# Graph neural network forward pass with an adjacency matrix built on chip

A Trainium2 kernel in raw Bass, and a series of changes to it. Each change is traced through the code, then its result is given.

The build phase finds edge ranges by counting, gathers edge pairs with gpsimd indirect transfers, and has the Vector engine turn them into one-hot tables that the Tensor engine multiplies into PSUM. The resulting adjacency matrix is packed to fp8 and stored in m["adj"] as 25 stages, while a parallel chain sums edge attributes into m["ea_sum"]. The layers phase runs the passes p over 13 column blocks. The first RB = 3 blocks stay in m["Ares"], whose bytes build also uses for work buffers, and the others pass through the two-slot Aring. Each engine has its own stream and semaphores order them, and a flag computed from edge counts selects a slow path that recomputes everything.

## The inputs

The reference program's inputs, by name, type and shape:

~~~text
x: float32 [6250, 64]
src: int32 [200000]
dst: int32 [200000]
edge_attr_16: float32 [200000, 16]
L0_gnn_W_l1: float32 [128, 64]
L0_gnn_b_l1: float32 [128]
L0_gnn_W_r1: float32 [128, 64]
L0_gnn_W_l2: float32 [64, 128]
L0_gnn_b_l2: float32 [64]
L0_gnn_W_r2: float32 [64, 128]
L1_gnn_W0: float32 [64, 144]
L1_gnn_b0: float32 [64]
L1_gnn_W1: float32 [64, 144]
L1_gnn_b1: float32 [64]
L1_gnn_W2: float32 [64, 144]
L1_gnn_b2: float32 [64]
L1_gnn_g0: float32 [64]
L1_gnn_be0: float32 [64]
L1_gnn_g1: float32 [64]
L1_gnn_be1: float32 [64]
~~~

## The kernel

This version passes the check below. Parts that the changes do not touch are left out, as marked.

~~~python
import math
from contextlib import ExitStack
import concourse.bass as bass
from concourse import mybir
N = 6250
E = 200000
NT = 49
NP = NT * 128
SW = 256
NST = 25
LASTW = NP - 24 * SW
TAIL = N - 48 * 128
LO = 2048.0
CS = 2.0 ** -9
EPS = 1e-5
Z = 4.5
NB = 13
RB = 3
def upto(d):
    return E * math.sqrt(min(d, N) / N)
def most(n):
    return n + Z * math.sqrt(n)
# ... lines 23 to 44 left out
BANK = 32
WINDOWS = [w for a in range(0, NP, BANK) for w in cut(a, a + BANK)]
SLOT = [(x // 4, j, qa, width, j == 0, j == len(w) - 1) for x, y, w in WINDOWS for j, (qa, width) in enumerate(w)]
NS = len(SLOT)
TS = -(-NS // 128)
HS = 64
NH = -(-NS // HS)
NBK = NP // BANK
RING = 5
LAST_OF = [max(k for k in range(NS) if SLOT[k][2] // 8 == b) for b in range(NBK)]
ORDER = []
PLACE = {}
SEGS = []
# ... lines 58 to 70 left out
QW = max(_at for _, _at in SEGS)
RW = 448
NR = -(-E // RW)
EP = 216064
PD = 32
NPW = NP // PD
PJ = [max(1, math.ceil(most(upto(PD * (w + 1)) - upto(PD * w)) / 128)) for w in range(NPW)]
PSLOT = [(w, j) for w in range(NPW) for j in range(PJ[w])]
NPS = len(PSLOT)
CH = 32
NCH = -(-NPS // CH)
PT = -(-NPW // 128)
PIECES = []
# ... lines 84 to 91 left out
LANDED = [sum(16 * len(PIECES[c]) for c in range(i % 3, i + 1, 3)) for i in range(NCH)]
CHUNKS = [range(max(0, h - 1) * NCH // (NH - 1), h * NCH // (NH - 1)) for h in range(NH)]
f32, f16, f8, i32, i16, u8, u16 = (mybir.dt.float32, mybir.dt.float16, mybir.dt.float8e4, mybir.dt.int32,
                                   mybir.dt.int16, mybir.dt.uint8, mybir.dt.uint16)
ALU = mybir.AluOpType
ACT = mybir.ActivationFunctionType
AX = mybir.AxisListType
ROUNDS = [(1, (0, 3)), (1, (6, 9)), (1, (12,)), (2, (1, 4)), (2, (7, 10)), (3, (2, 5)), (3, (8, 11))]
CHECKED = [(p, b) for p, blocks in ROUNDS for b in blocks]
FOLD = [(0, 13), (13, 25), (25, 37), (37, 49)]
def stage_width(s):
    return SW if s < NST - 1 else LASTW
def blk(b):
    return 512 if b < NB - 1 else LASTW
def scratch(x):
    return x[:].rearrange("p a b -> p (a b)").bitcast(f32).rearrange("p (a b) -> p a b", b=64)
def gnn(nc, ins, out):
    ctx = ExitStack()
    with ctx:
        def sb(name, shape, dt=f32):
            return ctx.enter_context(nc.sbuf_tensor(name, shape, dt))
        def sem(name):
            return ctx.enter_context(nc.semaphore(name))
        m = {
            "adj": nc.dram_tensor("adj", [NST, 128, NT * SW], f8, kind="Internal").ap(),
            "ea_sum": nc.dram_tensor("ea_sum", [33, NP], f32, kind="Internal").ap(),
            "y_d": nc.dram_tensor("y_d", [NP, 64], f32, kind="Internal").ap(),
            "agg": nc.dram_tensor("agg", [64, NB * 512], f32, kind="Internal").ap(),
            "rc_d": nc.dram_tensor("rc_d", [NP], f32, kind="Internal").ap(),
            "starts": nc.dram_tensor("starts", [PT * 128], i32, kind="Internal").ap(),
# ... lines 122 to 144 left out
def build(nc, ins, m):
    ctx = ExitStack()
    with ctx:
        def sb(name, shape, dt=f32):
            return ctx.enter_context(nc.sbuf_tensor(name, shape, dt))
        def ps(name, shape, dt=f32):
            return ctx.enter_context(nc.psum_tensor(name, shape, dt))
        def sem(name):
            return ctx.enter_context(nc.semaphore(name))
# ... lines 154 to 168 left out
        L = within(0, [128, TS + PT], f32)
# ... lines 170 to 174 left out
        G = within(0, [128, 4, RW], i32)
# ... lines 176 to 182 left out
        H = within(1, [128, 2, 26, 128], u16)
        D = within(1, [128, 4, 128], u16)
        Dv = within(1, [128, 2, 4, 128], u16)
        At = within(1, [128, 2, 128, 8, 2], u16)
        A = within(2, [128, 8, 128], u16)
        B = within(2, [128, 8, 128], u16)
# ... lines 189 to 202 left out
        PW = [ps(f"PW{i}", [128, 512]) for i in range(RING)]
        PT_ = ps("PT", [128, 2, 128])
        PA = [ps(f"PA{i}", [128, 512]) for i in range(2)]
# ... lines 206 to 238 left out
        SEQ = [0, 1, *range(TS, TS + PT), *range(2, TS)]
        NTH = {t: i for i, t in enumerate(SEQ)}
# ... lines 241 to 250 left out
        def _(sp):
            sp.dma_start(ends[:], ins["ends"].broadcast_to([128, NR])).then_inc(s_ends, 16)
            sp.dma_start(ww[:], ins["c_ww"]).then_inc(s_ends, 16)
            sp.dma_start(off[:], ins["c_off"]).then_inc(s_con, 16)
            sp.dma_start(nb[:], ins["c_nb"]).then_inc(s_con, 16)
            sp.dma_start(m["ident"][:], ins["c_id"]).then_inc(s_id, 16)
            sp.dma_start(io[:], ins["c_io"].rearrange("p (a b) -> p a b", b=16)).then_inc(s_con, 16)
            sp.dma_start(m["R"][:], ins["x"].rearrange("(t p) f -> p t f", p=128)).then_inc(s_x, 16)
            sp.dma_start(iop[:], ins["c_iop"].rearrange("p (a b) -> p a b", b=CH)).then_inc(s_con, 16)
            sp.dma_start(pb[:], ins["c_pb"].broadcast_to([128, NPS])).then_inc(s_con, 16)
            for name in ("sel", "istk", "scl", "wl1", "wr1", "w2", "b1", "gb"):
                sp.dma_start(m[name][:], ins["c_" + name]).then_inc(s_w, 16)
            sp.dma_start(m["b2"][:], ins["c_b2"].broadcast_to([128, 64])).then_inc(s_w, 16)
            for i in range(3):
                sp.dma_start(m["ws"][i][:], ins[f"c_ws{i}"]).then_inc(s_w, 16)
                sp.dma_start(m["wc"][i][:], ins[f"c_wc{i}"]).then_inc(s_w, 16)
            sp.wait_ge(s_sti, NTH[TS + PT - 1] + 1)
            with nc.allow_non_contiguous_dma(reason="small table"):
                sp.dma_start(m["starts"].rearrange("(t p) -> p t", p=128), wsti[:]).then_inc(s_psd, 16)
            sp.wait_ge(s_psd, 16)
            sp.dma_start(startr[:], m["starts"][0:NPW].rearrange("(o a) -> o a", o=1)).then_inc(s_str, 16)
            sp.wait_ge(s_str, 16)
            for c in range(NCH):
                if c >= 3:
                    sp.wait_ge(s_lo, c - 2)
                for w, j0, j1, i in PIECES[c]:
                    v = sp.value_load(startr[0:1, w:w + 1], min_val=0, max_val=E)
                    src = ins["erow"][bass.ds(v, 128 * PJ[w]), :].rearrange("(p j) f -> p j f", j=PJ[w])
                    sp.dma_start(eaf[:, c % 3, i:i + j1 - j0, :], src[:, j0:j1, :]).then_inc(s_el[c % 3], 16)
            for b in range(RB):
                if b == 0:
                    sp.wait_ge(s_sm, TS)
                    sp.wait_ge(s_lo, NCH)
                if b == 1:
                    sp.wait_ge(s_oh, NH)
                if b == 2:
                    sp.wait_ge(s_tr, TS)
                    sp.wait_ge(s_pp, NCH)
                    sp.wait_ge(s_eo[0], 16 * 13)
                    sp.wait_ge(s_eo[1], 16 * 12)
                for h in range(2):
                    sp.wait_ge(s_st[h], 16 * (b + 1))
                    sp.dma_start(m["Ares"][:, b, h, :], m["adj"][2 * b + h]).then_inc(m["s_res"][b], 16)
        @block.gpsimd
        def _(g):
            def first(t):
                i = NTH[t]
                g.wait_ge(s_L, i + 1)
                if i >= 4:
                    g.wait_ge(s_sti, i - 3)
                nc.gpsimd.indirect_dma_start(
                    out=G[:, i % 4, :], out_offset=None, in_=ins["dst"][0:NR * RW].rearrange("(a b) -> a b", b=RW),
                    in_offset=bass.IndirectOffsetOnAxis(ap=Li[:, t:t + 1], axis=0)).then_inc(s_G[i % 4], 16)
            def second(t):
                g.wait_ge(s_sti, NTH[t] + 1)
                if t >= 4:
                    g.wait_ge(s_nat, t - 3)
                nc.gpsimd.indirect_dma_start(
                    out=rows[:, t % 4].rearrange("p a b -> p (a b)"), out_offset=None, in_=ins["pairs"],
                    in_offset=bass.IndirectOffsetOnAxis(ap=sti[:, t:t + 1], axis=0)).then_inc(s_rows[t % 4], 16)
            def keep(st):
                n = NT * (SW if st < NST - 1 else LASTW)
                g.wait_ge(s_un, st + 1)
                g.dma_start(m["adj"][st, :, 0:n].bitcast(u8), stage[st % 2][:, 0:n // 2].bitcast(u8)).then_inc(s_st[st % 2], 16)
            for t in SEQ[0:4]:
                first(t)
            second(0)
            second(1)
            first(2)
            nc.gpsimd.memset(ea_flat[:], 1.0).then_inc(s_ones, 1)
            first(3)
            second(2)
            first(4)
            second(3)
            for h in range(NH + 2):
                if h % 2 and h // 2 + 5 < TS:
                    first(h // 2 + 5)
                if h % 2 and h // 2 + 4 < TS:
                    second(h // 2 + 4)
                for st in unpacked_after(h) if h <= NH else []:
                    keep(st)
                if h >= 1 and h <= NH:
                    for st in sums_after(h - 1):
                        n = SW if st < NST - 1 else LASTW
                        g.wait_ge(s_eas, st + 1)
                        g.dma_start(m["ea_sum"][:, st * SW:st * SW + n], eas[:, st % 2, 0:n]).then_inc(s_eo[st % 2], 16)
        @block.vector
        def _(v):
            count = [0]
            def tick(instr):
                count[0] += 1
                instr.then_inc(s_own, 1)
                return count[0]
            def own(instr):
                v.wait_ge(s_own, tick(instr))
            def first(t):
                own(nc.vector.tensor_scalar(jk[:, 0:NR], ends[:], ww[:, t:t + 1], None, ALU.is_lt, ALU.add,
                                            accum_out=L[:, t:t + 1]))
                nc.vector.tensor_copy(Li[:, t:t + 1], L[:, t:t + 1]).then_inc(s_L, 1)
                if t < TS:
                    own(nc.vector.tensor_scalar(Lo[:, t:t + 1], L[:, t:t + 1], float(RW), off[:, t:t + 1], ALU.mult,
                                                ALU.add))
                else:
                    own(nc.vector.tensor_single_scalar(Lo[:, t:t + 1], L[:, t:t + 1], float(RW), ALU.mult))
            def second(t):
                i = NTH[t]
                v.wait_ge(s_G[i % 4], 16 * (i // 4 + 1))
                own(nc.vector.tensor_scalar(jk[:], G[:, i % 4, :], ww[:, t:t + 1], None, ALU.is_lt, ALU.add,
                                            accum_out=c2[:, t:t + 1]))
                at = sti[:, t:t + 1] if t < TS else wsti[:, t - TS:t - TS + 1]
                nc.vector.tensor_tensor(at, Lo[:, t:t + 1], c2[:, t:t + 1], ALU.add).then_inc(s_sti, 1)
            def digits(t):
                v.wait_ge(s_tab, t + 1)
                if t:
                    v.wait_ge(s_sm, t)
                node, src, d = vs[:, t % 3, 0, :], vs[:, t % 3, 1, :], dig[:]
                op = nc.vector.tensor_scalar
                op(d[:, 0], src, 0x70, None, ALU.bitwise_and)
                op(d[:, 1], src, 0x0E, None, ALU.bitwise_and)
                op(d[:, 2], src, 0x1F00, None, ALU.bitwise_and)
                op(d[:, 3], node, -4, None, ALU.bitwise_and)
                op(d[:, 4], node, 4, 0x20, ALU.logical_shift_left, ALU.bitwise_and)
                op(d[:, 5], node, 6, 0x40, ALU.logical_shift_left, ALU.bitwise_and)
                op(d[:, 6], src, 3, 8, ALU.logical_shift_left, ALU.bitwise_and)
                op(d[:, 7], src, 4, 8, ALU.logical_shift_right, ALU.bitwise_and).then_inc(s_dig, 1)
                v.wait_ge(s_dig, 2 * t + 1)
                tt = nc.vector.tensor_tensor
                own(tt(d[:, 4:6], d[:, 4:6], base[:], ALU.bitwise_or))
                tt(d[:, 4:6], d[:, 4:6], d[:, 6:8], ALU.logical_shift_left).then_inc(s_dig, 1)
            def onehot(to, n, first_, table):
                shape = [128, n, 8, 16]
                return nc.vector.tensor_tensor(
                    to.rearrange("p v (g s) -> p v g s", s=16),
                    io[:, first_:first_ + n, :].rearrange("p v (o s) -> p v o s", o=1).broadcast_to(shape),
                    table.rearrange("p (o g s) -> p o g s", o=1, s=16).broadcast_to(shape), ALU.is_equal)
            def valued(to, of, n, table):
                return nc.vector.tensor_tensor(
                    to, of, table.bitcast(u16).rearrange("p (o s) -> p o s", o=1).broadcast_to([128, n, 128]), ALU.mult)
            def small(t):
                v.wait_ge(s_dig, 2 * t + 2)
                if t:
                    v.wait_ge(s_tr, t)
                d, w = dig[:], wide(t)
                onehot(B[:], 8, 8, d[:, 1])
# ... lines 395 to 398 left out
                valued(Bv[:], B[:], 8, d[:, 4])
                valued(Dv[:, t % 2, 0:w], D[:, 0:w], w, d[:, 5]).then_inc(s_sm, 1)
            def outer(to, a, b, na, nb_, n):
                return nc.vector.tensor_tensor(
# ... lines 403 to 405 left out
            def large(h):
# ... lines 407 to 409 left out
                if h % 2 == 0:
                    v.wait_ge(s_tr, t + 1)
                    v.wait_ge(s_sm, t + 1)
                shape = [128, HS, 8, 4, 2]
                nc.vector.tensor_tensor(
# ... lines 415 to 418 left out
                for i, n, w, o in SEGS[h][0]:
                    last = outer(key[:, h % 2, o:o + 26 * w * n], Dv[:, t % 2, 0:w, at + i:at + i + n],
                                 H[:, t % 2, :, at + i:at + i + n], w, 26, n)
                last.then_inc(s_oh, 1)
            def unpack(st):
                n = SW if st < NST - 1 else LASTW
                v.wait_ge(s_wev, min(NBK, 8 * st + 8))
                if st >= 2:
                    v.wait_ge(s_st[st % 2], 16 * (st // 2))
                if st == 0:
                    v.wait_ge(s_xl, 1)
# ... lines 430 to 434 left out
            def attributes(c):
# ... lines 436 to 438 left out
                if c >= 4:
                    v.wait_ge(s_pp, c - 3)
                own(nc.vector.tensor_tensor(vd[:, c % 2, 0:n], eaf[:, c % 3, 0:n, 16].bitcast(i32),
                                            pb[:, c * CH:c * CH + n], ALU.subtract))
# ... lines 443 to 446 left out
                nc.vector.scalar_tensor_tensor(ea16[:, r, 0:n, 16:32], ea16[:, r, 0:n, 0:16], -LO, eax[:, c % 2, 0:n, :],
                                               ALU.mult, ALU.add).then_inc(s_lo, 1)
            nc.vector.memset(base[:, 0], 0x40)
            nc.vector.memset(base[:, 1], 0x08)
# ... lines 451 to 466 left out
            for h in range(NH):
# ... lines 468 to 471 left out
                if h == 0:
                    v.wait_ge(s_xh, 1)
                    nc.vector.tensor_tensor(scratch(m["Xop"][1]), m["R"][:], m["Xop"][0][:, :, 0:64],
                                            ALU.subtract).then_inc(s_xd, 1)
                if h % 2 and t + 2 < TS:
                    digits(t + 2)
                if h % 2 and t + 5 < TS:
                    first(t + 5)
                if h % 2 and t + 4 < TS:
                    second(t + 4)
                for st in unpacked_after(h):
                    unpack(st)
                for c in CHUNKS[h]:
                    attributes(c)
            for st in unpacked_after(NH):
                unpack(st)
            v.wait_ge(s_w, 16 * 15)
            nc.vector.tensor_scalar(m["wl1"][:], m["wl1"][:], m["scl"][:, 0:1], None, ALU.mult)
            for i in range(3):
                nc.vector.tensor_scalar(m["ws"][i][:], m["ws"][i][:], m["scl"][:, 0:1], None, ALU.mult)
                nc.vector.tensor_scalar(m["wc"][i][:], m["wc"][i][:], m["scl"][0:97, 1:2], None, ALU.mult)
        @block.tensor
        def _(pe):
            def turn(t):
                pe.wait_ge(s_nat, t + 1)
                if t >= 1:
                    pe.wait_ge(s_tab, t)
                for i in range(2):
                    last = nc.tensor.transpose(PT_[:, i, :], nat[:, t % 2, i, :], m["ident"][:])
                last.then_inc(s_tp, 1)
            pe.wait_ge(s_id, 16)
            turn(0)
            turn(1)
            turn(2)
            begun = -1
            for h in range(NH):
                if h % 2 == 0 and h // 2 + 3 < TS:
                    turn(h // 2 + 3)
                pe.wait_ge(s_oh, h + 1)
                for k in range(h * HS, min(NS, h * HS + HS)):
                    _, _, qa, w, start, stop = SLOT[k]
# ... lines 513 to 531 left out
                for c in CHUNKS[h]:
                    pe.wait_ge(s_lo, c + 1)
                    n = min(CH, NPS - c * CH)
                    for i in range(n):
# ... lines 536 to 539 left out
                        last = nc.tensor.matmul(PA[st % 2][:, w % 8 * PD:w % 8 * PD + PD],
                                                ea_flat[:, c % 4, i * 33:i * 33 + 128], ohd[:, c % 4, :, i],
                                                start=j == 0, stop=j == PJ[w] - 1)
                    last.then_inc(s_pp, 1)
        @block.scalar
        def _(act):
# ... lines 546 to 556 left out
            def across(t):
                act.wait_ge(s_sm, t + 1)
                if t >= 2:
                    act.wait_ge(s_oh, 2 * (t - 1))
                nc.scalar.copy(At[:, t % 2], A[:].rearrange("p i (s o) -> p s i o", o=1).broadcast_to([128, 128, 8, 2]))
                nc.scalar.copy(Bt[:, t % 2], Bv[:].rearrange("p j s -> p s j")).then_inc(s_tr, 1)
            def high(c):
                n = min(CH, NPS - c * CH)
                r = c % 4
                act.wait_ge(s_el[c % 3], LANDED[c])
                if c >= 4:
                    act.wait_ge(s_pp, c - 3)
                if c >= 2:
                    act.wait_ge(s_lo, c - 1)
                nc.scalar.copy(ea16[:, r, 0:n, 0:16], eaf[:, c % 3, 0:n, 0:16])
                nc.scalar.mul(eax[:, c % 2, 0:n, :], eaf[:, c % 3, 0:n, 0:16], LO).then_inc(s_hi, 1)
# ... lines 573 to 581 left out
            def sums(st):
                n = SW if st < NST - 1 else LASTW
                act.wait_ge(s_pp, pa_end[st] + 1)
                if st >= 2:
                    act.wait_ge(s_eo[st % 2], 16 * (st // 2))
                nc.scalar.copy(eas[:, st % 2, 0:n], PA[st % 2][0:33, 0:n]).then_inc(s_eas, 1)
            act.wait_ge(s_con, 16 * 5)
# ... lines 589 to 617 left out
def layers(nc, ins, m, out):
    ctx = ExitStack()
    with ctx:
        def sb(name, shape, dt=f32):
            return ctx.enter_context(nc.sbuf_tensor(name, shape, dt))
        def ps(name, shape, dt=f32):
            return ctx.enter_context(nc.psum_tensor(name, shape, dt))
        def sem(name):
            return ctx.enter_context(nc.semaphore(name))
# ... lines 627 to 705 left out
            def _(sp):
                wrong = sp.value_load(m["flag"][0:1, 0:1], min_val=0, max_val=1)
                with sp.If(wrong == 1):
                    for k, part in enumerate(slow):
                        part.run_sync(sp)
                        meet(sp, k)
            @block.gpsimd
            def _(g):
                wrong = g.value_load(m["flag"][0:1, 0:1], min_val=0, max_val=1)
                with g.If(wrong == 1):
                    for k, part in enumerate(slow):
                        part.run_gpsimd(g)
                        meet(g, k)
            @block.vector
            def _(v):
                wrong = v.value_load(m["flag"][0:1, 0:1], min_val=0, max_val=1)
                with v.If(wrong == 1):
                    for k, part in enumerate(slow):
                        part.run_vector(v)
                        meet(v, k)
            @block.tensor
            def _(pe):
                wrong = pe.value_load(m["flag"][0:1, 0:1], min_val=0, max_val=1)
                with pe.If(wrong == 1):
                    for k, part in enumerate(slow):
                        part.run_tensor(pe)
                        meet(pe, k)
            @block.scalar
            def _(act):
                wrong = act.value_load(m["flag"][0:1, 0:1], min_val=0, max_val=1)
                with act.If(wrong == 1):
                    for k, part in enumerate(slow):
                        part.run_scalar(act)
                        meet(act, k)
class Stage:
# ... lines 741 to 751 left out
    def scalar(self, f):
        self.run_scalar = f
def restart(nc, ins, m, t, used):
    clear, load = Stage(), Stage()
    @clear.gpsimd
    def _(g):
        g.dma_reset()
        for one in used:
            g.sem_clear(one)
    @load.sync
    def _(sp):
        sp.dma_start(m["R"][:], ins["x"].rearrange("(t p) f -> p t f", p=128)).then_inc(t["s_again"], 16)
    @load.vector
    def _(v):
        v.wait_ge(t["s_again"], 16)
        nc.vector.tensor_tensor(m["R"][:], m["R"][:],
                                m["b2"][:].rearrange("p (o f) -> p o f", o=1).broadcast_to([128, NT, 64]), ALU.add)
    return clear, load
def general(nc, ins, m, t, p, sem, block):
# ... lines 771 to 793 left out
    def _(sp):
        sp.dma_start(gio, ins["c_iotaf"]).then_inc(s_y0, 16)
        if p >= 1:
            sp.wait_ge(s_y, 1)
            sp.dma_start(m["y_d"].rearrange("(t p) f -> p t f", p=128), scratch(m["Xop"][(p + 1) % 2])).then_inc(s_yd, 16)
        for half in halves:
            with sp.Fori(0, nch) as c:
                sp.wait_ge(s_free, 1).then_inc(s_free, -1)
                e = bass.ds(c * 128, 128)
                sp.dma_start(gi[:], ins["src"][e].rearrange("(p o) -> p o", o=1)).then_inc(s_idx, 16)
                sp.dma_start(gd[:], ins["dst"][e].rearrange("(p o) -> p o", o=1)).then_inc(s_idx, 16)
                if p < 0:
                    sp.dma_start(msg[:, 0:16], ins["ea"][e, :]).then_inc(s_idx, 16)
            for b in half:
                sp.wait_ge(s_e, b + 1)
                if p < 0:
                    sp.dma_start(m["ea_sum"][0:16, b * 512:b * 512 + blk(b)],
                                 goh[0:16, 0:blk(b)]).then_inc(s_ed, 16)
                    sp.dma_start(m["ea_sum"][32:33, b * 512:b * 512 + blk(b)],
                                 goh[16:17, 0:blk(b)]).then_inc(s_ed, 16)
                    sp.dma_start(m["ea_sum"][16:32, b * 512:b * 512 + blk(b)],
                                 t["rc"][0:16, 1, 0:blk(b)]).then_inc(s_ed, 16)
                    sp.wait_ge(s_ed, 48 * (b + 1))
                else:
                    sp.dma_start(m["agg"][:, b * 512:b * 512 + blk(b)], goh[0:64, 0:blk(b)]).then_inc(s_ed, 16)
                    sp.wait_ge(s_ed, 16 * (b + 1))
    @block.gpsimd
    def _(g):
        if p >= 1:
            g.wait_ge(s_yd, 16)
        src = ins["x"] if p <= 0 else m["y_d"]
        for half in halves:
            with g.Fori(0, nch):
                if p < 0:
                    g.wait_ge(s_idx, 48).then_inc(s_idx, -48)
                    nc.gpsimd.memset(msg[:, 16:17], 1.0).then_inc(s_msg, 1)
                else:
                    g.wait_ge(s_idx, 32).then_inc(s_idx, -32)
                    nc.gpsimd.indirect_dma_start(
                        out=msg[:], out_offset=None, in_=src,
                        in_offset=bass.IndirectOffsetOnAxis(ap=gi[:, 0:1], axis=0)).then_inc(s_gat, 16)
                    g.wait_ge(s_gat, 16)
                    g.dma_reset()
                    g.sem_clear(s_gat)
                    g.sem_inc(s_msg, 1)
    @block.vector
    def _(v):
        if p >= 1:
            X = m["Xop"][p % 2]
            nc.vector.scalar_tensor_tensor(scratch(m["Xop"][(p + 1) % 2]), X[:, :, 64:128], 1 / LO,
                                           X[:, :, 0:64], ALU.mult, ALU.add).then_inc(s_y, 1)
        nc.vector.memset(goh, 0.0)
        nc.vector.memset(t["rc"][:, 1, :], 0.0)
        nc.vector.memset(msg[:], 0.0).then_inc(s_k, 1)
        v.wait_ge(s_y0, 16)
        for h, half in enumerate(halves):
# ... lines 850 to 852 left out
            with v.Fori(0, nch):
# ... lines 854 to 856 left out
                for b in half:
                    v.wait_ge(s_go, 1).then_inc(s_go, -1)
                    nc.vector.tensor_scalar(goh, gio, gf[:, 0:1], -512.0 * b, ALU.subtract,
                                            ALU.is_equal).then_inc(s_oh, 1)
                v.wait_ge(s_go, 1)
                v.sem_inc(s_free, 1)
# ... lines 863 to 866 left out
            for i, b in enumerate(half):
# ... lines 868 to 880 left out
                elif p >= 2:
                    nc.vector.tensor_tensor(goh[0:64, 0:n], flat[i][:, 0:n],
                                            m["F"][0:64, b * 512:b * 512 + n], ALU.add).then_inc(s_e, 1)
                else:
                    nc.vector.tensor_copy(goh[0:rows, 0:n], flat[i][:, 0:n]).then_inc(s_e, 1)
# ... lines 886 to 889 left out
    def _(pe):
        pe.wait_ge(s_k, 1)
        for h, half in enumerate(halves):
            if h:
                pe.wait_ge(s_zz, 2)
            for i, b in enumerate(half):
                last = nc.tensor.matmul(flat[i], msg[:, 0:rows], goh, start=True, stop=False)
            last.then_inc(s_k2, 1)
            with pe.Fori(0, nch):
                for i, b in enumerate(half):
                    pe.wait_ge(s_oh, 1).then_inc(s_oh, -1)
                    nc.tensor.matmul(flat[i], msg[:, 0:rows], goh, start=False,
                                     stop=False).then_inc(s_go, 1)
            pe.wait_ge(s_zz, 2 * h + 1)
            for i, b in enumerate(half):
                last = nc.tensor.matmul(flat[i], msg[:, 0:rows], goh, start=False, stop=True)
            last.then_inc(s_z, 1)
            if p in (0, 1):
                pe.wait_ge(t["s_ea"], 16)
                for b in half:
                    pe.wait_ge(s_k, 1 + 3 * b)
                    n = blk(b)
                    nc.tensor.matmul(t["PB"][:, 0:n], m["sel"][64:97, 0:64],
                                     m["F"][64:97, b * 512:b * 512 + n], start=True,
                                     stop=True).then_inc(s_rc, 1)
def setup(nc, ins, m, t, past, block):
    s_bp = t["s_bp"]
    slow = type(block) is Stage
    @block.gpsimd
    def _(g):
        if slow:
            g.dma_reset()
            for used in past():
                g.sem_clear(used)
        else:
            for i in range(2):
                g.wait_ge(m["s_st"][i], 16 * (13 - i))
                g.wait_ge(m["s_eo"][i], 16 * (13 - i))
    @block.sync
    def _(sp):
        if not slow:
            for i in range(2):
                sp.wait_ge(m["s_eo"][i], 16 * (13 - i))
        sp.dma_start(t["cnt"][:], m["ea_sum"][32, 0:NP].rearrange("(p c) -> p c", p=16)).then_inc(t["s_cl"], 16)
        sp.dma_start(m["F"][0:64, :], ins["xT"]).then_inc(t["s_xt"], 16)
        if not slow:
            for b in range(2):
                for h in range(2):
                    if b == 1 and h == 0:
                        sp.wait_ge(m["s_st"][1], 16 * 12)
                    sp.dma_start(t["Aring"][:, b, h, :],
                                 m["adj"][2 * (RB + b) + h]).then_inc(t["s_ar"][b][h], 16)
        sp.dma_start(m["F"][64:97, 0:NP], m["ea_sum"][:, 0:NP]).then_inc(t["s_ea"], 16)
    @block.tensor
    def _(pe):
        for i in range(3):
            last = nc.tensor.matmul(t["PB"][:, i:i + 1], m["wc"][i][64:97, :], m["scl"][64:97, 2:3], start=True,
                                    stop=True)
        last.then_inc(s_bp, 1)
    @block.scalar
    def _(act):
        act.wait_ge(s_bp, 1)
        nc.scalar.copy(t["bag"][:, 4:7], t["PB"][:, 0:3])
# ... lines 953 to 964 left out
def propagate(nc, m, t, p, sem, out, past, block):
    F, R, Xop, Xnew = m["F"], m["R"], m["Xop"][p % 2], m["Xop"][(p + 1) % 2]
    S, rc, hT, dd, sq, stt = (t[k] for k in ("S", "rc", "hT", "dd", "sq", "st"))
    PM, PC, PH, PG = t["PM"], t["PC"], t["PH"], t["PG"]
# ... lines 969 to 991 left out
    def tiles(b):
        return (4, 128) if b < NB - 1 else (1, 128)
    def ring(b):
        i = (NB - RB) * p + b - RB
        return i % 2, i // 2 + 1
    @block.sync
    def _(sp):
        def factors(b):
            n, c = blk(b), b * 512
            if b >= 2:
                sp.wait_ge(s_r, b - 1)
            src = (m["rc_d"] if p <= 1 else m["ea_sum"][32, :])[c:c + n].rearrange("(o n) -> o n", o=1)
            rows = 128 if p <= 1 else 64
            sp.dma_start(rc[0:rows, b % 2, 0:n], src.broadcast_to([rows, n])).then_inc(s_c[b % 2], 16)
        if p == 0:
            sp.wait_ge(t["s_cr"], 3)
            sp.dma_start(m["rc_d"].rearrange("(p c) -> p c", p=16), t["cnt"][:]).then_inc(t["s_cd"], 16)
            sp.wait_ge(t["s_cd"], 16)
        factors(0)
        factors(1)
        for b in range(RB):
            factors(b + 2)
        for b in range(RB, NB):
            if b + 2 < NB:
                factors(b + 2)
            nxt = b + 2 if b + 2 < NB else b + 2 - (NB - RB)
            if slow or b + 2 >= NB and p == 4:
                continue
            i = ring(b)[0]
            sp.wait_ge(t["s_mm"], mm0 + b + 1)
            if (p, b) in CHECKED:
                sp.wait_ge(t["s_ck"], CHECKED.index((p, b)) + 1)
            if p == 0 and not slow and nxt >= NB - 2:
                sp.wait_ge(m["s_st"][0], 16 * 13)
            for h in range(2 if nxt < NB - 1 else 1):
                n = stage_width(2 * nxt + h)
                sp.dma_start(t["Aring"][:, i, h, 0:NT * n], m["adj"][2 * nxt + h, :, 0:NT * n]).then_inc(
                    t["s_ar"][i][h], 16)
    @block.gpsimd
    def _(g):
        if past():
            g.dma_reset()
            for used in past():
                g.sem_clear(used)
        def hand_over(b):
            n = blk(b)
            if b >= 2:
                g.wait_ge(s_g if p == 1 else s_h, b - 1)
            nc.gpsimd.memset(S[64:128, b % 2, 0:n], 0.0).then_inc(s_t1, 1)
            g.dma_start(S[0:64, b % 2, 0:n], m["agg"][:, b * 512:b * 512 + n]).then_inc(s_t2, 16)
            g.wait_ge(s_t1, b + 1)
            g.wait_ge(s_t2, 16 * (b + 1))
            g.sem_inc(s_ok, 1)
        def write(b):
            g.wait_ge(s_gd, b + 1)
            if b < NB - 1:
                g.dma_start(out[b * 512:(b + 1) * 512, :].rearrange("(j q) f -> q j f", q=128),
                            dd[:, b % 2]).then_inc(s_o[b % 2], 16)
            else:
                g.dma_start(out[b * 512:N, :], dd[0:TAIL, b % 2, 0]).then_inc(s_o[b % 2], 16)
        for b in range(NB + 3):
            if b < NB and slow:
                hand_over(b)
            if p == 4 and b >= 3:
                write(b - 3)
        if p == 4:
            g.wait_ge(s_o[0], 16 * 7)
            g.wait_ge(s_o[1], 16 * 6)
    def landed(engine, b):
        if b < RB:
            engine.wait_ge(m["s_res"][b], 32)
            return t["Ares"][:, b]
        i, k = ring(b)
        engine.wait_ge(t["s_ar"][i][0], 16 * k)
        if b < NB - 1:
            lag = sum(1 for z in range(p) if ((NB - RB) * z + NB - 1 - RB) % 2 == i)
            engine.wait_ge(t["s_ar"][i][1], 16 * (k - lag))
        return t["Aring"][:, i]
    @block.tensor
# ... lines 1071 to 1160 left out
    def _(v):
        k = [0]
        s_own = sem("own")
        def own(instr):
            k[0] += 1
            instr.then_inc(s_own, 1)
            v.wait_ge(s_own, k[0])
        def norm(b, P, n, final):
# ... lines 1169 to 1177 left out
            own(nc.vector.tensor_tensor(q, d, d, ALU.mult))
            nc.vector.tensor_reduce(s[:, 2, 0:n], q, AX.X, ALU.add).then_inc(s_a, 1)
            v.wait_ge(s_a2, b + 1)
            own(nc.vector.reciprocal(s[:, 1, 0:n], s[:, 3, 0:n]))
# ... lines 1182 to 1186 left out
        def sums(b):
# ... lines 1188 to 1198 left out
            else:
# ... lines 1200 to 1207 left out
                if p >= 2:
                    last = nc.vector.tensor_tensor(to[0:64], to[0:64], F[0:64, c:c + n], ALU.add)
                last.then_inc(s_S, 1)
            v.wait_ge(s_S, b + 1)
            if p <= 1:
                v.sem_inc(s_r, 1)
            else:
                nc.vector.scalar_tensor_tensor(F[0:64, c:c + n], rc[0:64, b % 2, 0:n], 1.0, F[0:64, c:c + n],
                                               ALU.add, ALU.mult).then_inc(s_r, 1)
        def check(b):
            if slow or (p, b) not in CHECKED:
                return
            a = landed(v, b)
            r = next(i for i, (q, blocks) in enumerate(ROUNDS) if q == p and b in blocks)
            new = b == ROUNDS[r][1][0]
            if new and r:
                v.wait_ge(t["s_rd"], 4 * r)
            for s in range(2 if b < NB - 1 else 1):
                n = stage_width(2 * b + s) // 4
                of = a[:, s, 0:NT * 4 * n].bitcast(u16).rearrange("p (h z q) -> p h z q", h=NT, z=2)
                to = t["acc"].rearrange("p (h z q) -> p h z q", h=13, z=2)[:, :, :, 0:n]
                for h0, h1 in FOLD:
                    if new and s == 0 and h0 == 0:
                        if n < 64:
                            own(nc.vector.memset(t["acc"], 0))
                        own(nc.vector.tensor_copy(to, of[:, h0:h1]))
                    else:
                        own(nc.vector.tensor_tensor(to[:, 0:h1 - h0], to[:, 0:h1 - h0], of[:, h0:h1], ALU.add))
            v.sem_inc(t["s_ck"], 1)
        def tell(i):
            fl = t["fl"]
            if i == 4:
                v.wait_ge(t["s_rd"], 4 * len(ROUNDS))
                nc.vector.tensor_reduce(t["dsum"][:, 7, :], t["dsum"][:, 0:7, :].rearrange("p r i -> p i r"), AX.X,
                                        ALU.add).then_inc(s_tot, 1)
            if i == 8:
                v.wait_ge(s_told, 1)
                own(nc.vector.tensor_copy(fl[:, 0:8], PC[0:1, 0:8]))
                own(nc.vector.tensor_tensor(fl[:, 8:12], fl[:, 0:4], fl[:, 4:8], ALU.is_equal))
                own(nc.vector.tensor_reduce(fl[:, 12:13], fl[:, 4:8], AX.X, ALU.add))
                own(nc.vector.tensor_single_scalar(fl[:, 12:13], fl[:, 12:13], float(E), ALU.is_equal))
                own(nc.vector.tensor_reduce(fl[:, 13:14], fl[:, 8:13], AX.X, ALU.min))
                own(nc.vector.tensor_single_scalar(m["flag"][:, 0:1], fl[:, 13:14], 0.5, ALU.is_lt))
        def rest(b):
            n, P = tiles(b)
            c = slice(4 * b, 4 * b + n)
            pg = PG[b % 2][0:P, 0:n]
            def split(x):
                own(nc.vector.tensor_copy(Xnew[0:P, c, 0:64], x))
                low = sq[0:P, b % 2, 0:n, :]
                own(nc.vector.tensor_tensor(low, x, Xnew[0:P, c, 0:64], ALU.subtract))
                nc.vector.tensor_single_scalar(Xnew[0:P, c, 64:128], low, LO, ALU.mult).then_inc(s_x, 1)
            if p == 0:
                v.wait_ge(s_g, b + 1)
                if b == 0 and not slow:
                    v.wait_ge(m["s_st"][0], 16 * 13)
                nc.vector.tensor_tensor(R[0:P, c, :], pg[:, :, 64:128], R[0:P, c, :], ALU.add)
                split(pg[:, :, 0:64])
                v.sem_inc(s_gd, 1)
            elif p == 1:
                v.wait_ge(s_g, b + 1)
                nc.vector.tensor_tensor(R[0:P, c, :], pg[:, :, 0:64], R[0:P, c, :], ALU.add).then_inc(s_v, 1)
                v.wait_ge(s_v, b + 1)
                norm(b, P, n, False).then_inc(s_gd, 1)
                v.wait_ge(s_gd, b + 1)
                split(R[0:P, c, :])
            elif p in (2, 3):
                v.wait_ge(s_hr, b + 1)
                w = blk(b) if b < NB - 1 else TAIL
                nc.vector.bn_stats(t["bst"][:, b, :], F[0:64, b * 512:b * 512 + w]).then_inc(s_v, 1)
            else:
                v.wait_ge(s_g, b + 1)
                nc.vector.tensor_tensor(R[0:P, c, :], pg[:, :, 0:64], R[0:P, c, :], ALU.add).then_inc(s_v, 1)
                v.wait_ge(s_v, b + 1)
                norm(b, P, n, True).then_inc(s_gd, 1)
        if p == 0:
            cnt, s_cr = t["cnt"], t["s_cr"]
            if not slow:
                own(nc.vector.tensor_tensor(R[:], R[:],
                                            m["b2"][:].rearrange("p (o f) -> p o f", o=1).broadcast_to([128, NT, 64]),
                                            ALU.add))
            v.wait_ge(t["s_cl"], 16)
            if not slow:
                own(nc.vector.tensor_reduce(t["csum"][:], cnt[:].rearrange("p (c i) -> p i c", i=4), AX.X, ALU.add))
            nc.vector.tensor_single_scalar(cnt[:], cnt[:], 1.0, ALU.max).then_inc(s_cr, 1)
            v.wait_ge(s_cr, 1)
            nc.vector.reciprocal(cnt[:], cnt[:]).then_inc(s_cr, 1)
            v.wait_ge(s_cr, 2)
            nc.vector.tensor_single_scalar(cnt[:], cnt[:], 1 / CS, ALU.mult).then_inc(s_cr, 1)
        lag = 1 if p in (1, 2, 3) else 2
        for i in range(NB + lag + 1):
            if 1 <= i <= NB:
                sums(i - 1)
            if i >= lag + 1:
                rest(i - lag - 1)
            if i < NB:
                check(i)
            if p == 4 and not slow:
                tell(i)
        if p in (2, 3):
            bag, l = t["bag"], p - 2
            v.wait_ge(s_v, NB)
            own(nc.vector.bn_aggr(bag[:, 0:2], t["bst"][:]))
            nc.vector.tensor_single_scalar(bag[:, 2:3], bag[:, 1:2], EPS, ALU.add).then_inc(s_a, 1)
            v.wait_ge(s_a2, 1)
            own(nc.vector.reciprocal(bag[:, 2:3], bag[:, 3:4]))
            own(nc.vector.tensor_tensor(bag[:, 2:3], bag[:, 2:3], m["gb"][:, 2 * l:2 * l + 1], ALU.mult))
            own(nc.vector.tensor_tensor(bag[:, 1:2], bag[:, 0:1], bag[:, 2:3], ALU.mult))
            nc.vector.tensor_tensor(bag[:, 3:4], m["gb"][:, 2 * l + 1:2 * l + 2], bag[:, 1:2], ALU.subtract)
# ... lines 1317 to 1379 left out
    def _(act):
        for b in range(NB + 2):
            if b < NB:
                n, c = blk(b), b * 512
                nc.scalar.activation(F[0:64, c:c + n], F[0:64, c:c + n], ACT.Relu, bias=bag[:, 3:4],
                                     scale=bag[:, 2:3]).then_inc(s_a, 1)
            if b >= 2:
                n, P = tiles(b - 2)
                act.wait_ge(s_v, b - 1)
                nc.scalar.mul(Xop[0:P, 4 * (b - 2):4 * (b - 2) + n, 64:128], low[0:P, b % 2, 0:n, :],
                              LO).then_inc(s_l, 1)
    @block.tensor
    def _(pe):
        for b in range(NB + 2):
            if b >= 2 and not slow:
                pe.wait_ge(s_l, b - 1)
                multiply(nc, t, t["Ares"][:, 0], Xop, 0, range(4 * (b - 2), min(NT, 4 * (b - 1))))
            if b >= NB:
                continue
            n, P = tiles(b)
            pe.wait_ge(s_a, b + 1)
            if b >= 2:
                pe.wait_ge(s_v, b - 1)
            for j in range(n):
                last = nc.tensor.transpose(t["PG"][b % 2][0:P, j, 0:64],
                                           F[0:64, b * 512 + j * 128:b * 512 + j * 128 + P],
                                           m["ident"][0:64, 0:64])
            last.then_inc(s_t, 1)
    @block.vector
    def _(v):
        for b in range(NB):
            n, P = tiles(b)
            c = slice(4 * b, 4 * b + n)
            x = t["PG"][b % 2][0:P, 0:n, 0:64]
            v.wait_ge(s_t, b + 1)
            nc.vector.tensor_copy(Xop[0:P, c, 0:64], x).then_inc(s_y, 1)
            v.wait_ge(s_y, b + 1)
            if b >= 2:
                v.wait_ge(s_l, b - 1)
            nc.vector.tensor_tensor(low[0:P, b % 2, 0:n, :], x, Xop[0:P, c, 0:64], ALU.subtract).then_inc(s_v, 1)
def kernel(**inputs):
# ... lines 1421 to 1453 left out
    arr["c_io"] = np.tile(np.repeat(np.concatenate(steps).astype(np.int16), 16), (128, 1))
    arr["c_iop"] = np.tile(np.repeat(np.arange(PD, dtype=np.int16), CH), (128, 1))
    arr["c_pb"] = np.array([PD * w for w, _ in PSLOT], np.int16)[None, :]
    arr["c_iotaf"] = np.tile(np.arange(512, dtype=np.float32), (128, 1))
# ... lines 1458 to 1474 left out
    for name, v in arr.items():
        v = np.ascontiguousarray(v)
        arrays["in_" + name] = v
        ins[name] = nc.dram_tensor("in_" + name, v.shape, mybir.dt.from_np(v.dtype), kind="ExternalInput").ap()
    out = nc.dram_tensor("out", [N, 64], f32, kind="ExternalOutput").ap()
# ... lines 1480 to 1483 left out
~~~

## The check

Each version is built for the chip and then run in the instruction-level simulator with its race detector on. The run must end, and the outputs must be finite and agree with the reference within bounds. A version can fail by a data race (a PSUM bank conflict among them), a semaphore race, a deadlock, NaN or inf, wrong values, a read of memory that it has not written, or a refusal by the build. The simulator fills memory that was never written with NaN and refuses most reads of bytes that still belong to an earlier tile.

## Change 1, to the kernel above

~~~diff
--- before.py
+++ after.py
@@ -490,6 +490,9 @@
             for i in range(3):
                 nc.vector.tensor_scalar(m["ws"][i][:], m["ws"][i][:], m["scl"][:, 0:1], None, ALU.mult)
                 nc.vector.tensor_scalar(m["wc"][i][:], m["wc"][i][:], m["scl"][0:97, 1:2], None, ALU.mult)
+            nc.vector.tensor_tensor(m["R"][:], m["R"][:],
+                                    m["b2"][:].rearrange("p (o f) -> p o f", o=1).broadcast_to([128, NT, 64]),
+                                    ALU.add)
         @block.tensor
         def _(pe):
             def turn(t):
@@ -1282,10 +1285,6 @@
                 norm(b, P, n, True).then_inc(s_gd, 1)
         if p == 0:
             cnt, s_cr = t["cnt"], t["s_cr"]
-            if not slow:
-                own(nc.vector.tensor_tensor(R[:], R[:],
-                                            m["b2"][:].rearrange("p (o f) -> p o f", o=1).broadcast_to([128, NT, 64]),
-                                            ALU.add))
             v.wait_ge(t["s_cl"], 16)
             if not slow:
                 own(nc.vector.tensor_reduce(t["csum"][:], cnt[:].rearrange("p (c i) -> p i c", i=4), AX.X, ALU.add))
~~~

The change moves the in-place add of m["b2"] into m["R"] on the fast path from the p == 0 part of propagate to the end of build's vector stream, where it has no semaphore of its own. Two things are to be checked: whether every read of the bare m["R"] in build ends before the add writes it, and whether the sum is complete before rest(b) reads R.

At h == 0 the Vector stream waits with `v.wait_ge(s_xh, 1)` for the rounded copy in `m["Xop"][0][:, :, 0:64]`, and then its subtract reads `m["R"][:]`. `CHUNKS[0]` is an empty range, so every attributes call comes at h of 1 or more, and its `own` call on vd waits for an instruction queued behind that subtract. The Trainium skill (PSUM — Partial Sum Buffer) states that the Vector queue is strict FIFO, so the subtract has ended. `v.wait_ge(s_w, 16 * 15)` covers b2: 8 named tables, b2 and 6 weight loads make 15. The add writes R after its bare reads.

In propagate with p == 0 and slow false, the `own` call on `t["csum"]` and the waits on s_cr for 1 and 2 follow the add on the Vector queue. Each awaits an instruction behind it. lag is 2, so rest(0) first runs at i == 3, and the sum is complete there. With slow true, restart reloads R and adds b2 itself, so each path adds it once.

Verdict: it passes the check.

Result: the version passed the check.

## Change 2, on top of change 1

~~~diff
--- before.py
+++ after.py
@@ -490,9 +490,6 @@
             for i in range(3):
                 nc.vector.tensor_scalar(m["ws"][i][:], m["ws"][i][:], m["scl"][:, 0:1], None, ALU.mult)
                 nc.vector.tensor_scalar(m["wc"][i][:], m["wc"][i][:], m["scl"][0:97, 1:2], None, ALU.mult)
-            nc.vector.tensor_tensor(m["R"][:], m["R"][:],
-                                    m["b2"][:].rearrange("p (o f) -> p o f", o=1).broadcast_to([128, NT, 64]),
-                                    ALU.add)
         @block.tensor
         def _(pe):
             def turn(t):
@@ -1262,8 +1259,6 @@
                 nc.vector.tensor_single_scalar(Xnew[0:P, c, 64:128], low, LO, ALU.mult).then_inc(s_x, 1)
             if p == 0:
                 v.wait_ge(s_g, b + 1)
-                if b == 0 and not slow:
-                    v.wait_ge(m["s_st"][0], 16 * 13)
                 nc.vector.tensor_tensor(R[0:P, c, :], pg[:, :, 64:128], R[0:P, c, :], ALU.add)
                 split(pg[:, :, 0:64])
                 v.sem_inc(s_gd, 1)
@@ -1299,8 +1294,10 @@
                 sums(i - 1)
             if i >= lag + 1:
                 rest(i - lag - 1)
-            if i < NB:
-                check(i)
+            if 1 <= i < NB:
+                check(i - 1)
+            if i == NB + lag:
+                check(NB - 1)
             if p == 4 and not slow:
                 tell(i)
         if p in (2, 3):
~~~

The change deletes the add of m["b2"] from build's vector stream, deletes the s_st[0] wait in rest, runs check(0) to check(11) one step later, and moves check(NB - 1) to the loop's last step. Two things are to be checked: whether m["b2"] is still added to m["R"] once when slow is false, and whether the last s_st[0] transfer has finished reading its stage before rest(0) writes any byte they share.

In the version it starts from, the fast path gets b2 from one add, the last instruction of build's vector stream; propagate no longer holds one. The diff deletes that add and puts none in its place. The add in restart belongs to a `Stage`, and `slow = type(block) is Stage` makes that the slow path, entered only under `wrong == 1`. `m["flag"]` comes from edge counts compared with each other and with `float(E)`, so a missing bias does not raise it. With slow false, b2 is added zero times. rest(b) at p == 0 adds `pg[:, :, 64:128]` to bare x, and at p == 1 that R is normalised and split into the next input, so every row is carried forward without its bias.

The even stages 0 to 24 raise s_st[0] to 13 * 16 = 208, and setup's gpsimd stream still waits for 16 * (13 - 0) = 208, a wait that holds the gpsimd stream and does not by itself order rest(0) on the Vector engine. The shifted calls still run check(0) to check(12) once each. The fault is the lost term, and the outputs are wrong.

Verdict: it gives wrong values.

Result: the version gave wrong values.

~~~text
output 0 (6250, 64): relative error 1.331e-01 (under 2e-2 is asked for); farthest at (746, 28): -0.5033851265907288 for 2.7341654300689697
~~~

## Change 3, on top of change 1

~~~diff
--- before.py
+++ after.py
@@ -361,8 +361,6 @@
                 nc.vector.tensor_tensor(at, Lo[:, t:t + 1], c2[:, t:t + 1], ALU.add).then_inc(s_sti, 1)
             def digits(t):
                 v.wait_ge(s_tab, t + 1)
-                if t:
-                    v.wait_ge(s_sm, t)
                 node, src, d = vs[:, t % 3, 0, :], vs[:, t % 3, 1, :], dig[:]
                 op = nc.vector.tensor_scalar
                 op(d[:, 0], src, 0x70, None, ALU.bitwise_and)
~~~

The change deletes from digits(t) the wait for s_sm to reach t, so that dig is rewritten without a semaphore between it and small(t - 1). Two things are to be checked: whether every reader of the old dig stands earlier in the vector queue than digits(t), and whether queue order alone keeps the new writes behind those reads, the valued call on d[:, 5] included.

dig has a single copy, with no index by t. small(t) reads its rows in place: `onehot(B[:], 8, 8, d[:, 1])`, `valued(Bv[:], B[:], 8, d[:, 4])` and the call on d[:, 5], whose completion raises s_sm. The Vector engine itself raises s_sm, so the version it starts from could pass `v.wait_ge(s_sm, t)` only with small(t - 1) earlier in the queue. The readers do stand earlier.

Before digits(1) writes, one wait remains, `v.wait_ge(s_tab, t + 1)`, for a count of 2. It speaks for vs being ready and for no Vector read of dig. The next wait, s_dig at 2 * 1 + 1 = 3, stands behind all eight writes. `op(d[:, 0], src, 0x70, None, ALU.bitwise_and)` therefore starts to overwrite the rows that small(0) reads with no completion of its last reads awaited in between.

The Trainium skill (VectorE: DVE Perf Modes) draws the last input of one op as consumed before the next issues, but adds that a next op that is not held starts earlier, so queue order alone does not secure these reads. The race detector wants a wait or an explicit drain even within the Vector queue, and dig is a data race.

Verdict: it fails with a data race.

Result: the version failed with a data race.

~~~text
RaceCondition: Single-core race (core 0)
WRITE(Ares) without proper synchronization with prior op READ(Ares) which is DVE instruction #48, but this WRITE is only synchronized with DVE instructions through #47.
Prior Instruction I-4078 : DVE TensorTensor out=[dt.uint16@Ares_set+25088:[[37632, 128], [1, 1024]]] in=[dt.int16@Ares_set+1008:[[37632, 128], [16, 8], [0, 8], [1, 16]], dt.int16@Ares_set+9840:[[37632, 128], [0, 8], [1, 128]]] op=AluOpType.is_equal 
Current Instruction I-4084 : DVE TensorScalarPtr wait:S[s_tab]>=2 out=[dt.int16@Ares_set+9840:[[37632, 128], [1, 128]]] in=[dt.int16@Ares_set+9456:[[37632, 128], [1, 128]], 112] op0=AluOpType.bitwise_and reverse0=False op1=AluOpType.bypass reverse1=False apply_transpose=False is_tensor_scalar_addr=False is_scalar_tensor_tensor=False is_tensor_tensor_scan=False negate_second_output=False 
~~~

## Change 4, to the kernel above

~~~diff
--- before.py
+++ after.py
@@ -1021,18 +1021,15 @@
             sp.wait_ge(t["s_mm"], mm0 + b + 1)
             if (p, b) in CHECKED:
                 sp.wait_ge(t["s_ck"], CHECKED.index((p, b)) + 1)
-            if p == 0 and not slow and nxt >= NB - 2:
-                sp.wait_ge(m["s_st"][0], 16 * 13)
             for h in range(2 if nxt < NB - 1 else 1):
                 n = stage_width(2 * nxt + h)
                 sp.dma_start(t["Aring"][:, i, h, 0:NT * n], m["adj"][2 * nxt + h, :, 0:NT * n]).then_inc(
                     t["s_ar"][i][h], 16)
     @block.gpsimd
     def _(g):
-        if past():
-            g.dma_reset()
-            for used in past():
-                g.sem_clear(used)
+        g.dma_reset()
+        for used in past():
+            g.sem_clear(used)
         def hand_over(b):
             n = blk(b)
             if b >= 2:
~~~

The change deletes the s_st[0] wait before the last Aring refills of p == 0, and makes propagate's gpsimd stream call g.dma_reset() even when past() is empty. Two things are to be checked: whether the last even stages of m["adj"] have landed before those refills read them, and whether no gpsimd transfer is outstanding at any g.dma_reset() that the change adds.

The refills that lose the wait are nxt = 11 at b = 9, stages 22 and 23, and nxt = 12 at b = 10, stage 24. Stage 23 is the twelfth odd one, and setup's sync stream holds `sp.wait_ge(m["s_st"][1], 16 * 12)`. For the even ones, rest(0) keeps `v.wait_ge(m["s_st"][0], 16 * 13)` and runs at i = 3. sums(9) follows on the same stream at i = 10 and, after `v.wait_ge(s_S, b + 1)`, makes the tenth increment of s_r. At b = 9 the sync stream first calls factors(11), which waits for s_r of 10. Both refills read landed stages.

With slow false, setup's gpsimd stream waits for 208 and 192 on s_st and s_eo, which covers all 50 stores. The gathers are older: keep(24) follows unpack(24), which waits for s_wev of NBK = 196, every block made from gathered rows. hand_over runs only when slow and waits for s_t2 each time; general waits for s_gat; write belongs to p == 4 and is closed by waits on s_o. No gpsimd transfer is outstanding at an added reset.

Verdict: it passes the check.

Result: the version passed the check.
